# A change to a kernel

A Trainium2 kernel in raw Bass. Each change is traced through the code before it is run; then its result is given, and at the end why.

## The inputs

From the reference program:

~~~python
kernel_name = 'mk_cond_resid_d2_seqx_r2_4dc504'
~~~

The reference program's inputs, by name, type and shape:

~~~text
x: float32 [8, 1024, 512]
itok_B_0_8: int32 [8]
condB_tauraws: float32 [8]
cond_256: float32 [8, 128]
condB_bn2: float32 [8]
cond_1024: float32 [8, 512]
L0_cond_W1: float32 [10, 512, 128]
L0_cond_b1: float32 [10, 128]
L0_cond_W2: float32 [10, 128, 512]
L0_cond_b2: float32 [10, 512]
L0_cond_gamma: float32 [10, 512]
L0_cond_beta: float32 [10, 512]
L1_cond_tau_ctx: float32 []
L1_cond_Wg: float32 [512, 1024]
L1_cond_bg: float32 [512]
L1_cond_Wn1: float32 [128, 512]
L1_cond_bn1: float32 [128]
L1_cond_Wsoma: float32 [512, 512]
L1_cond_bsoma: float32 [512]
L1_cond_Wtemp: float32 [512, 512]
L1_cond_btemp: float32 [512]
L1_cond_Wout: float32 [512, 512]
L1_cond_gamma: float32 [512]
L1_cond_beta: float32 [512]
~~~

## The kernel

This version passes the check below. Parts that the changes do not touch are left out, as marked.

~~~python
import concourse.bass as bass
from concourse import mybir
from contextlib import ExitStack
P = 128
BATCHES, SEQ, C = 8, 1024, 512
A = 128
D = 8
LANGS = 10
TOK = 512
TILES = BATCHES * SEQ // TOK
NB = TOK // P
NC = C // P
L = 32
NI = P // L
NQ = 4
NH = D // NQ
SPANS = TOK // L
LEVELS = 10
EPS = 1e-5
HC = C // 2
PIECES = NB * NH * 2
AT_DBITS = 0
AT_DMASK = AT_DBITS + 5 * L
AT_QBITS = AT_DMASK + L
AT_QMASK = AT_QBITS + 5 * 32
AT_TBITS = AT_QMASK + 32
AT_RBITS = AT_TBITS + 5 * L
AT_IMASK = AT_RBITS + 5
AT_EBITS = AT_IMASK + NI
AT_EMASK = AT_EBITS + 5
BITS = AT_EMASK + D
AL_JD, AL_Q, AL_ROW, AL_CTX = 0, 1, 3, 11
ALS = 12
def cond_resid_kernel(nc, x, xc, ids, w1, w2, b1, b2, g0, be0, wg, wn1, wsoma, wtemp, wout, wn2,
                      bg, g1, be1, cols, taus, bn2, blend, eye, bits, out):
    F = mybir.dt.float32
    R = mybir.dt.float32r
    ALU = mybir.AluOpType
    ACT = mybir.ActivationFunctionType
    AX = mybir.AxisListType
    out_tiles = out.rearrange("b (h t) c -> (b h) t c", t=TOK)
    ctx = ExitStack()
    with ctx:
        def sb(name, shape, dt=F):
            return ctx.enter_context(nc.sbuf_tensor(name, shape, dt))
        def sb_two_ways(name, shape):
            with nc.sbuf_tensor(f"{name}_f", shape, F) as plain:
                pass
            return plain, sb(f"{name}_r", shape, R)
        def bank(name):
            return ctx.enter_context(nc.psum_tensor(name, [P, 512], F))
        def sem(name):
            return ctx.enter_context(nc.semaphore(name))
# ... lines 54 to 58 left out
        Wn1 = [sb("Wn1_hi", [P, NC, A], R), Wn1_lo]
# ... lines 60 to 68 left out
        W1 = sb("W1", [P, NC, A])
        W2_raw, W2_lo = sb_two_ways("W2", [P, C])
        W2 = [sb("W2_hi", [P, C], R), W2_lo]
        b2_row = sb("b2_row", [P, C])
        gamma0_row = sb("gamma0_row", [P, C])
        beta0_row = sb("beta0_row", [P, C])
        ident = sb("ident", [P, P])
        w_qs = sb("w_qs", [P, NH, C])
        w_jd = sb("w_jd", [P, C])
        Epow_raw, Epow_lo = sb_two_ways("Epow", [P, NB, P])
        Epow = [sb("Epow_hi", [P, NB, P], R), Epow_lo]
        Eend_raw, Eend_lo = sb_two_ways("Eend", [P, P])
        Eend = [sb("Eend_hi", [P, P], R), Eend_lo]
        grep = [sb(f"grep_{n}", [P, NI, C]) for n in range(2)]
        x_t = grep[0]
        xT = grep[1]
        x1_back = grep[1]
        hid, hid_lo = sb_two_ways("T_sb0", [P, C])
        T_sb1, hid_hi = sb_two_ways("T_sb1", [P, C])
        T_sb = [hid, T_sb1]
        x1 = [sb(f"x1_{n}", [P, NB, C]) for n in range(2)]
        x1T = [sb(f"x1T_{p}", [P, NC, TOK], R) for p in ("hi", "lo")]
        seq = [sb(f"seq_{p}", [P, NC, TOK], R) for p in ("hi", "lo")]
        Arep = sb("Arep", [P, NB * NI, NH, L])
        Bm = sb("Bm", [P, NB, NI, D])
        g, soma_hi = sb_two_ways("g", [P, NB, C])
        U = sb("U", [P, 4, NI, HC])
        res = U[:, 0:2, :, :].rearrange("p n i c -> p (n i c)").rearrange("p (b c) -> p b c", c=C)
        ema = U[:, 2:4, :, :].rearrange("p n i c -> p (n i c)").rearrange("p (n t) -> p n t", t=TOK)
        m_nat = U[:, 3, NI - 1, 0:NB * D].rearrange("p (b d) -> p b d", d=D)
        m_rep = U[:, 3, NI - 1, 64:64 + NB * NI * NH].rearrange("p (x h) -> p x h", h=NH)
        spare0, V_hi = sb_two_ways("V_hi", [P, C])
        spare1, V_lo = sb_two_ways("V_lo", [P, C])
        V = [V_hi, V_lo]
        soma, soma_lo = sb_two_ways("soma", [P, NC, TOK])
        stats = sb("stats", [P, 16 * NB])
        columns = sb("columns", [P, 11])
        col, alpha_ctx, b1_col = columns[:, 0:9], columns[:, 9:10], columns[:, 10:11]
        Wn2 = sb("Wn2", [P, D])
# ... lines 108 to 114 left out
        g_dram = nc.dram_tensor("g_blocks", [NB, P, C], F, kind="Internal").ap()
        x1_dram = nc.dram_tensor("x1_tiles", [2, P, NB * C], F, kind="Internal").ap()
# ... lines 117 to 139 left out
        ld_xT = sem("ld_xT")
        ld_back = sem("ld_back")
        ld_w1, ld_w2, ld_b2, ld_norm = sem("ld_w1"), sem("ld_w2"), sem("ld_b2"), sem("ld_norm")
# ... lines 143 to 146 left out
        names = {"h": 1, "temp": 4, "n1": 1, "soma": 4, "trx": 4, "tt": 4, "out": 4, "y": 4, "wg": 4,
                 "m": 1, "mrep": 1, "S": 1, "Uused": PIECES // 2, "T": 4, "carry": 1}
        full = {n: sem(f"{n}_full") for n in names}
        blend_spread = sem("blend_spread")
        split_hi = sem("split_hi")
        somahi_ready, w2hi_ready, hidhi_ready = sem("somahi_ready"), sem("w2hi_ready"), sem("hidhi_ready")
        somalo_ready, w2lo_ready, hidlo_ready = sem("somalo_ready"), sem("w2lo_ready"), sem("hidlo_ready")
        h_ready, gate_ready, h1_ready, soma_ready = sem("h_ready"), sem("gate_ready"), sem("h1_ready"), sem("soma_ready")
        msig_ready, sig_ready, x1hi_ready = sem("msig_ready"), sem("sig_ready"), sem("x1hi_ready")
        T_ready, thi_ready, out_copied, emahi_ready = sem("T_ready"), sem("thi_ready"), sem("out_copied"), sem("emahi_ready")
        scaled_ready, carry_ready = sem("scaled_ready"), sem("carry_ready")
        setup_exp = sem("setup_exp")
        split_lo = [sem(f"split_lo{n}") for n in range(6)]
        setup_step = sem("setup_step")
        blend_ready = sem("blend_ready")
        tablehi_ready, tablelo_ready = sem("tablehi_ready"), sem("tablelo_ready")
        Vhi_ready, Vlo_ready, carrylo_ready = sem("Vhi_ready"), sem("Vlo_ready"), sem("carrylo_ready")
        tables_ready = sem("tables_ready")
        sg_ready, ln1_step = sem("sg_ready"), sem("ln1_step")
        y_ready, ln0_step, x1_ready = sem("y_ready"), sem("ln0_step"), sem("x1_ready")
        m_pre, m_ready, Bm_ready, mrep_ready, A_ready = sem("m_pre"), sem("m_ready"), sem("Bm_ready"), sem("mrep_ready"), sem("A_ready")
        pre_ready, g_ready, U_ready, V_ready = sem("pre_ready"), sem("g_ready"), sem("U_ready"), sem("V_ready")
        ema_ready, last_kept, emalo_ready = sem("ema_ready"), sem("last_kept"), sem("emalo_ready")
        x1lo_ready, tlo_ready = sem("x1lo_ready"), sem("tlo_ready")
        last_var, last_centred = sem("last_var"), sem("last_centred")
# ... lines 172 to 175 left out
        def state_rows(tile):
            return slice(0, P - D if tile & 1 else P)
        def earlier_rows(tile):
            return slice(0, P if tile & 1 else P - D)
        def upto(per_tile, tile, j):
            return tile * per_tile + (j + 1)
        def parts_of(k):
            return 0 < k <= TILES, 0 <= k < TILES, 0 <= k + 1 < TILES
        def groups_of(k):
            has_prev, has_cur, has_next = parts_of(k)
            order = []
            if has_prev:
                order += [("temp", k - 1, 0), ("temp", k - 1, 1)]
            if has_next and k != 0:
                order += [("h", k + 1, 0)]
            if has_prev:
                order += [("temp", k - 1, 2), ("temp", k - 1, 3)]
            if has_next:
                order += [("y", k + 1, b) for b in range(NB)]
            if k == -1:
                order += [("h", 1, 0)]
            if has_prev:
                order += [("out", k - 1, b) for b in range(NB)]
            if has_cur:
                order += [("soma", k, 0)] + [("wg", k, b) for b in range(NB)]
                order += [("soma", k, 1), ("soma", k, 2), ("tt", k, 0), ("soma", k, 3)]
                order += [("tt", k, b) for b in range(1, NB)]
            if has_next:
                order += [("trx", k + 1, 2), ("trx", k + 1, 3)]
# ... lines 205 to 209 left out
        def bank_of(name, tile, j):
            return ring[place[name, tile, j] % len(ring)]
        def free_bank(pe, name, tile, j):
            at = place[name, tile, j] - len(ring)
            if at >= 0:
                before, its_tile, its_j = groups[at]
                pe.wait_ge(read_by[before], upto(names[before], its_tile, its_j))
            return bank_of(name, tile, j)
        def spans_of(tile, b):
            return x1[tile & 1] if b == 3 else grep[b % 2]
        def spans_in(tile, b):
            return (grep_in[2], 64 * upto(1, tile, 0)) if b == 3 else (grep_in[b % 2], 64 * upto(2 - b % 2, tile, b // 2))
        def turned_bank(tile, n):
            return Tp[n] if n < 2 else bank_of("trx", tile, n)
        inner_bank = Tp[0]
        block = ctx.enter_context(nc.Block())
        @block.sync
        def _(sp):
            def load_language(batch):
                one = sp.value_load(lang[0:1, batch:batch + 1], min_val=0, max_val=LANGS - 1)
                sp.dma_start(W1[:, :, :], w1[bass.ds(one, 1)].rearrange("a (n p) m -> p (a n) m", p=P)).then_inc(ld_w1, 16)
                sp.dma_start(b1_col, b1[bass.ds(one, 1)].rearrange("a (p m) -> p (a m)", p=P)).then_inc(ld_w1, 16)
                sp.dma_start(W2_raw[:, :], w2[bass.ds(one, 1)].rearrange("a p m -> p (a m)")).then_inc(ld_w2, 16)
                sp.dma_start(b2_row[:, :], b2[bass.ds(one, 1)].to_broadcast([P, C])).then_inc(ld_b2, 16)
                if batch == 0:
                    load_x(0)
                for row, src in ((gamma0_row, g0), (beta0_row, be0)):
                    sp.dma_start(row[:, :], src[bass.ds(one, 1)].to_broadcast([P, C])).then_inc(ld_norm, 16)
            def load_split(n, src):
                sp.dma_start(halves[n][2], src.rearrange("(n p) m -> p n m", p=P)).then_inc(ld_split[n], 16)
            def load_x(tile):
                sp.dma_start(x_t[:, :, :], x[tile].rearrange("(n p) c -> p n c", p=P)).then_inc(ld_x, 16)
            def load_xT(tile):
                sp.dma_start(xT[:, :, :], xc[tile].rearrange("(n p) t -> p n t", p=P)).then_inc(ld_xT, 16)
            def keep_x1(tile):
                sp.wait_ge(x1_ready, upto(4, tile, NB - 1))
                sp.dma_start(x1_dram[tile & 1], x1[tile & 1][:, :, :].rearrange("p b c -> p (b c)")).then_inc(x1_stored, 16)
# ... lines 247 to 266 left out
            def second_loads():
                sp.wait_ge(x1_ready, upto(4, 0, NB - 1))
                load_x(1)
                load_split(4, wtemp)
                load_split(5, wout)
                keep_x1(0)
            def slot(k):
                has_prev, has_cur, has_next = parts_of(k)
                def repeat_spans(b):
                    sp.wait_ge(g_stored[b], 16 * upto(1, k, 0))
                    if b == 2:
                        sp.wait_ge(U_ready, upto(PIECES, k, 3))
                    elif b == 3:
                        sp.wait_ge(g_ready, upto(4, k, b))
                        sp.wait_ge(x1_stored, 16 * upto(1, k, 0))
                    elif b == 0 and has_next:
                        sp.wait_ge(x1_ready, upto(4, k + 1, NB - 1))
                    for q in range(NQ):
                        sp.dma_start(spans_of(k, b)[q * L:(q + 1) * L, :, :],
                                     g_dram[b].rearrange("(i s) c -> s i c", i=NI)).then_inc(spans_in(k, b)[0], 16)
                if has_prev:
                    if has_next:
                        if k & 1:
                            load_language((k + 1) // 2)
                        sp.wait_ge(U_ready, upto(PIECES, k - 1, PIECES // 2 - 1))
                        load_xT(k + 1)
                        sp.wait_ge(U_ready, upto(PIECES, k - 1, 3 * PIECES // 4 - 1))
                        load_x(k + 1)
                        sp.wait_ge(full["h"], upto(1, k + 1, 0))
                    else:
                        sp.wait_ge(U_ready, upto(PIECES, k - 1, PIECES // 2 - 1))
                    sp.dma_start(x1_back[:, :, :].rearrange("p b c -> p (b c)"), x1_dram[(k - 1) & 1]).then_inc(ld_back, 16)
                    for b in range(NB):
# ... lines 300 to 315 left out
        def _(pool):
            def split_low(n):
                hi, lo, raw = halves[n]
                nc.gpsimd.tensor_tensor(lo, raw, hi.bitcast(F), ALU.subtract).then_inc(split_lo[n], 1)
            nc.gpsimd.memset(minus_half, -0.5).then_inc(half_ready, 1)
            pool.wait_ge(half_ready, 1)
            def slot(k):
                has_prev, has_cur, has_next = parts_of(k)
                new = x1[(k + 1) & 1]
                if k == 1:
                    pool.wait_ge(U_ready, upto(PIECES, 0, PIECES - 1))
                    pool.wait_ge(split_hi, 6)
                    split_low(5)
                if has_next:
                    pool.wait_ge(ld_x, 16 * upto(1, k + 1, 0))
                    if k & 1:
                        pool.wait_ge(ld_b2, 16 * ((k + 1) // 2 + 1))
                    if has_prev:
                        pool.wait_ge(U_ready, upto(PIECES, k - 1, PIECES - 1))
                        pool.wait_ge(x1_stored, 16 * upto(1, k - 1, 0))
                    for b in range(NB):
                        nc.gpsimd.tensor_tensor(new[:, b, :], x_t[:, b, :], b2_row[:, :], ALU.add).then_inc(xb2_ready, 1)
                    if k & 1:
                        pool.wait_ge(ld_norm, 32 * ((k + 1) // 2 + 1))
                    elif k == 0:
                        pool.wait_ge(y_ready, upto(4, 1, NB - 1))
                    for b in range(NB):
                        pool.wait_ge(xb2_ready, upto(4, k + 1, b))
                        nc.gpsimd.tensor_tensor(x_t[:, b, :], x_t[:, b, :], beta0_row[:, :], ALU.add).then_inc(xbeta_ready, 1)
                if has_prev:
                    pool.wait_ge(ld_back, 16 * upto(1, k - 1, 0))
                    if k == 1:
                        pool.wait_ge(ld_rows, 16 * 4)
                    for b in range(NB):
                        nc.gpsimd.tensor_tensor(x1_back[:, b, :], x1_back[:, b, :], beta1_row[:, :], ALU.add).then_inc(x1b_ready, 1)
                if has_next:
                    pool.wait_ge(ln0_step, upto(13, k + 1, 8))
                    nc.gpsimd.tensor_tensor(rstd0, rstd0, minus_half, ALU.pow).then_inc(rstd0_ready, 1)
                    if not has_cur:
                        pool.wait_ge(split_hi, 2)
                        pool.wait_ge(x1_ready, upto(4, 0, NB - 1))
                        split_low(1)
                if has_prev and not has_cur:
                    for b in range(NB):
                        pool.wait_ge(last_var, b + 1)
                        nc.gpsimd.tensor_tensor(rstd1[:, b:b + 1], rstd1[:, b:b + 1], minus_half[:, b:b + 1],
                                                ALU.pow).then_inc(rstd1_ready, 1)
                elif has_prev:
                    pool.wait_ge(ln1_step, upto(13, k - 1, 8))
                    nc.gpsimd.tensor_tensor(rstd1, rstd1, minus_half, ALU.pow).then_inc(rstd1_ready, 1)
                    for b in range(NB):
                        pool.wait_ge(scaled_ready, upto(4, k - 1, b))
                        pool.wait_ge(x1b_ready, upto(4, k - 1, b))
                        nc.gpsimd.tensor_tensor(res[:, b, :], res[:, b, :], x1_back[:, b, :], ALU.add).then_inc(res_ready, 1)
            for k in range(-1, TILES + 1):
                slot(k)
        @block.scalar
        def _(act):
            def split(n):
                act.wait_ge(ld_split[n], 16)
                hi, lo, raw = halves[n]
                nc.scalar.activation(hi, raw, ACT.Identity).then_inc(split_hi, 1)
            def slot(k):
                has_prev, has_cur, has_next = parts_of(k)
                def soma_gelu(e):
                    act.wait_ge(full["soma"], upto(4, k, e))
                    nc.scalar.activation(soma[:, e, :], bank_of("soma", k, e)[:, :], ACT.Gelu,
                                         bias=col[:, 1 + e:2 + e]).then_inc(soma_ready, 1)
                def hidden_high(tile):
                    act.wait_ge(full["h"], upto(1, tile, 0))
                    ps = bank_of("h", tile, 0)
                    nc.scalar.activation(ps[:, :], ps[:, :], ACT.Relu, bias=b1_col).then_inc(h_ready, 1)
                    act.wait_ge(h_ready, upto(1, tile, 0))
                    if tile == 1:
                        act.wait_ge(full["y"], upto(4, 0, NB - 1))
                    nc.scalar.activation(hid_hi[:, :], ps[:, :], ACT.Identity).then_inc(hidhi_ready, 1)
                def x1_high(n):
                    act.wait_ge(full["trx"], upto(4, k + 1, n))
                    nc.scalar.activation(x1T[0][:, n, :], turned_bank(k + 1, n)[:, :], ACT.Identity).then_inc(x1hi_ready, 1)
                def trace_high(b):
                    act.wait_ge(full["tt"], upto(4, k, b))
                    nc.scalar.activation(seq[0][:, :, b * P:(b + 1) * P],
                                         bank_of("tt", k, b)[:, :].rearrange("p (n t) -> p n t", n=NC),
                                         ACT.Identity).then_inc(thi_ready, 1)
                def soma_gated(e):
                    ps = bank_of("temp", k - 1, e)
                    act.wait_ge(full["temp"], upto(4, k - 1, e))
                    nc.scalar.activation(ps[:, :], ps[:, :], ACT.Sigmoid, bias=col[:, 5 + e:6 + e]).then_inc(gate_ready, 1)
                    act.wait_ge(sg_ready, upto(4, k - 1, e))
                    nc.scalar.activation(soma_hi[:, e, :], ps[:, :], ACT.Identity).then_inc(somahi_ready, 1)
                if has_prev:
                    soma_gated(0)
                    soma_gated(1)
                if has_next:
                    if k & 1:
                        act.wait_ge(ld_w2, 16 * ((k + 1) // 2 + 1))
                        nc.scalar.activation(W2[0][:, :], W2_raw[:, :], ACT.Identity).then_inc(w2hi_ready, 1)
                    if k != 0:
                        hidden_high(k + 1)
                if has_prev:
                    soma_gated(2)
                    soma_gated(3)
                if has_cur:
                    for n in range(NC):
                        act.wait_ge(ema_ready, upto(4, k, n))
                        nc.scalar.activation(seq[0][:, n, :], ema[:, n, :], ACT.Identity).then_inc(emahi_ready, 1)
                    nc.scalar.activation(ema_last, ema[:, :, TOK - 1], ACT.Identity).then_inc(last_kept, 1)
                    act.wait_ge(full["n1"], upto(1, k, 0))
                    nc.scalar.activation(hid[:, :], inner_bank[:, :], ACT.Gelu, bias=col[:, 0:1]).then_inc(h1_ready, 1)
                if has_prev and has_cur:
                    for b in range(NB):
                        act.wait_ge(full["out"], upto(4, k - 1, b))
                        nc.scalar.activation(res[:, b, :], bank_of("out", k - 1, b)[:, :], ACT.Identity).then_inc(out_copied, 1)
                if has_prev and has_cur:
                    act.wait_ge(rstd1_ready, upto(1, k - 1, 0))
                    for b in range(NB):
                        act.wait_ge(ln1_step, upto(13, k - 1, 9 + b))
                        nc.scalar.activation(res[:, b, :], res[:, b, :], ACT.Identity, scale=rstd1[:, b:b + 1]).then_inc(scaled_ready, 1)
                if has_cur:
                    soma_gelu(0)
                def store_spans(b):
                    act.wait_ge(g_ready, upto(4, k, b))
                    nc.scalar.dma_start(g_dram[b], g[:, b, :]).then_inc(g_stored[b], 16)
                def open_gate(b):
                    act.wait_ge(pre_ready, upto(4, k, b))
                    nc.scalar.activation(g[:, b, :], g[:, b, :], ACT.Sigmoid).then_inc(sig_ready, 1)
                def states_high():
                    rows = state_rows(k)
                    act.wait_ge(V_ready, upto(1, k, 0))
                    nc.scalar.activation(V_hi[rows, :], smp[rows, :], ACT.Identity).then_inc(Vhi_ready, 1)
                def trace(b):
                    act.wait_ge(full["T"], upto(4, k, b))
                    nc.scalar.activation(T_sb[b % 2][:, :], Tp[b % 2][:, :], ACT.Identity).then_inc(T_ready, 1)
                if has_cur:
                    if k == 0:
                        split(4)
                        split(5)
                    open_gate(0)
                    act.wait_ge(m_pre, upto(1, k, 0))
                    nc.scalar.activation(m_nat, m_nat, ACT.Sigmoid).then_inc(msig_ready, 1)
                    if k == 0:
                        act.wait_ge(tables_ready, 1)
                        nc.scalar.activation(Epow[0][:, :, :], Epow_raw[:, :, :], ACT.Identity).then_inc(tablehi_ready, 1)
                        nc.scalar.activation(Eend[0][:, :], Eend_raw[:, :], ACT.Identity).then_inc(tablehi_ready, 1)
                    store_spans(0)
                    for b in range(1, NB):
# ... lines 462 to 473 left out
                    if not k & 1:
                        act.wait_ge(full["carry"], k // 2 + 1)
                        nc.scalar.activation(V_hi[96:128, :], smp[96:128, :], ACT.Identity).then_inc(carry_ready, 1)
                    if has_next:
                        soma_gelu(3)
# ... lines 479 to 488 left out
                if has_next:
                    for n in range(NC):
                        x1_high(n)
            act.wait_ge(ld_small, 96)
            nc.scalar.activation(alpha[:, 0, :], alpha[:, 0, :], ACT.Exp).then_inc(setup_exp, 1)
            act.wait_ge(blend_ready, 1)
            nc.scalar.activation(blend_c, blend_c, ACT.Exp).then_inc(setup_exp, 1)
            act.wait_ge(blend_spread, 1)
            for hh in range(NH):
                nc.scalar.activation(w_qs[:, hh, :], Tp[hh][:, :], ACT.Identity)
            nc.scalar.activation(w_jd[:, :], smp[:, :], ACT.Identity).then_inc(setup_exp, 1)
            for k in range(-1, TILES + 1):
                slot(k)
        @block.vector
        def _(dve):
            steps = [0]
            def link(ins):
                steps[0] += 1
                ins.then_inc(setup_step, 1)
                dve.wait_ge(setup_step, steps[0])
            V_ = nc.vector
            def split(n):
                dve.wait_ge(split_hi, n + 1)
                hi, lo, raw = halves[n]
                V_.tensor_tensor(lo, raw, hi.bitcast(F), ALU.subtract).then_inc(split_lo[n], 1)
            def small_tables():
                dve.wait_ge(ld_small, 96)
                link(V_.tensor_reduce(blend_s, blend_c, AX.X, ALU.max))
                V_.tensor_tensor(blend_c, blend_c, blend_s.unsqueeze(2).to_broadcast([P, NC, D]), ALU.subtract).then_inc(blend_ready, 1)
                dve.wait_ge(setup_exp, 1)
                link(V_.tensor_scalar(alpha[:, 0, :], alpha[:, 0, :], 1.0, None, ALU.add))
# ... lines 520 to 534 left out
                def bits_at(at, width):
                    return con[:, at:at + 5 * width].rearrange("p (n t) -> p n t", n=5)
# ... lines 537 to 570 left out
            def slot(k):
# ... lines 572 to 574 left out
                def x1_low(n):
                    dve.wait_ge(x1hi_ready, upto(4, k + 1, n))
                    V_.tensor_tensor(x1T[1][:, n, :], turned_bank(k + 1, n)[:, :], x1T[0][:, n, :].bitcast(F),
                                     ALU.subtract).then_inc(x1lo_ready, 1)
                def context(n):
                    if n == 0:
                        if has_cur:
                            dve.wait_ge(full["Uused"], upto(PIECES // 2, k, 6))
                        else:
                            dve.wait_ge(blend_spread, 1)
                    V_.tensor_tensor_scan(ema[:, n, :], alpha_ctx.to_broadcast([P, TOK]), turned_bank(k + 1, n)[:, :],
                                          0.0 if odd else ema_last[:, n:n + 1], ALU.mult, ALU.add).then_inc(ema_ready, 1)
                def trace_low(b):
                    dve.wait_ge(thi_ready, upto(4, k, b))
                    at = slice(b * P, (b + 1) * P)
                    V_.tensor_tensor(seq[1][:, :, at], bank_of("tt", k, b)[:, :].rearrange("p (n t) -> p n t", n=NC),
                                     seq[0][:, :, at].bitcast(F), ALU.subtract).then_inc(tlo_ready, 1)
                def soma_gated(e):
                    dve.wait_ge(gate_ready, upto(4, k - 1, e))
                    ps = bank_of("temp", k - 1, e)
                    V_.tensor_tensor(ps[:, :], ps[:, :], soma[:, e, :], ALU.mult).then_inc(sg_ready, 1)
                    dve.wait_ge(somahi_ready, upto(4, k - 1, e))
                    V_.tensor_tensor(soma_lo[:, e, :], ps[:, :], soma_hi[:, e, :].bitcast(F),
                                     ALU.subtract).then_inc(somalo_ready, 1)
                def hidden_low(tile):
                    dve.wait_ge(hidhi_ready, upto(1, tile, 0))
                    V_.tensor_tensor(hid_lo[:, :], bank_of("h", tile, 0)[:, :], hid_hi[:, :].bitcast(F),
                                     ALU.subtract).then_inc(hidlo_ready, 1)
                def context_low():
                    for n in range(NC):
                        dve.wait_ge(emahi_ready, upto(4, k, n))
                        V_.tensor_tensor(seq[1][:, n, :], ema[:, n, :], seq[0][:, n, :].bitcast(F), ALU.subtract).then_inc(emalo_ready, 1)
                if has_prev:
                    soma_gated(0)
                    soma_gated(1)
                if has_next:
                    if k & 1:
                        dve.wait_ge(w2hi_ready, (k + 1) // 2 + 1)
                        V_.tensor_tensor(W2[1][:, :], W2_raw[:, :], W2[0][:, :].bitcast(F),
                                         ALU.subtract).then_inc(w2lo_ready, 1)
                    if k != 0:
                        hidden_low(k + 1)
                if has_prev:
                    soma_gated(2)
                    soma_gated(3)
                def output_statistics(b):
                    dve.wait_ge(out_copied, upto(4, k - 1, b))
                    V_.bn_stats(stats1[:, b, :], res[:, b, :]).then_inc(ln1_step, 1)
                def output_centred():
                    for b in range(NB):
                        dve.wait_ge(ln1_step, upto(13, k - 1, b))
                        V_.bn_aggr(mv1[:, b, :], stats1[:, b, :]).then_inc(ln1_step, 1)
                    dve.wait_ge(ln1_step, upto(13, k - 1, 7))
                    V_.tensor_scalar(rstd1, mv1[:, :, 1], EPS, None, ALU.add).then_inc(ln1_step, 1)
                    for b in range(NB):
                        V_.scalar_tensor_tensor(res[:, b, :], res[:, b, :], mv1[:, b, 0:1], gamma1_row[:, :],
                                                ALU.subtract, ALU.mult).then_inc(ln1_step, 1)
                def last_output_centred(b):
                    ps = bank_of("out", k - 1, b)
                    at = 13 * (k - 1) + 2 * b
                    dve.wait_ge(full["out"], upto(4, k - 1, b))
                    V_.bn_stats(stats1[:, b, :], ps[:, :]).then_inc(ln1_step, 1)
                    dve.wait_ge(ln1_step, at + 1)
                    V_.bn_aggr(mv1[:, b, :], stats1[:, b, :]).then_inc(ln1_step, 1)
                    dve.wait_ge(ln1_step, at + 2)
                    V_.tensor_scalar(rstd1[:, b:b + 1], mv1[:, b, 1:2], EPS, None, ALU.add).then_inc(last_var, 1)
                    V_.scalar_tensor_tensor(res[:, b, :], ps[:, :], mv1[:, b, 0:1], gamma1_row[:, :],
                                            ALU.subtract, ALU.mult).then_inc(last_centred, 1)
                def last_output(b):
                    dve.wait_ge(rstd1_ready, TILES - 1 + b + 1)
                    dve.wait_ge(last_centred, b + 1)
                    dve.wait_ge(x1b_ready, upto(4, k - 1, b))
                    V_.scalar_tensor_tensor(res[:, b, :], res[:, b, :], rstd1[:, b:b + 1], x1_back[:, b, :],
                                            ALU.mult, ALU.add).then_inc(res_ready, 1)
# ... lines 649 to 657 left out
                def input_sum(b):
                    dve.wait_ge(full["y"], upto(4, k + 1, b))
                    dve.wait_ge(xb2_ready, upto(4, k + 1, b))
                    V_.tensor_tensor(new[:, b, :], bank_of("y", k + 1, b)[:, :], new[:, b, :], ALU.add).then_inc(y_ready, 1)
                def input_statistics():
                    for b in range(NB):
                        dve.wait_ge(y_ready, upto(4, k + 1, b))
                        V_.bn_stats(stats0[:, b, :], new[:, b, :]).then_inc(ln0_step, 1)
                    for b in range(NB):
                        dve.wait_ge(ln0_step, upto(13, k + 1, b))
                        V_.bn_aggr(mv0[:, b, :], stats0[:, b, :]).then_inc(ln0_step, 1)
                    dve.wait_ge(ln0_step, upto(13, k + 1, 7))
                    V_.tensor_scalar(rstd0, mv0[:, :, 1], EPS, None, ALU.add).then_inc(ln0_step, 1)
                def input_centred(b):
                    if b == 0 and k & 1:
                        dve.wait_ge(ld_norm, 32 * ((k + 1) // 2 + 1))
                    V_.scalar_tensor_tensor(new[:, b, :], new[:, b, :], mv0[:, b, 0:1], gamma0_row[:, :],
                                            ALU.subtract, ALU.mult).then_inc(ln0_step, 1)
                def layer_input(b):
                    if b == 0:
                        dve.wait_ge(rstd0_ready, upto(1, k + 1, 0))
                    dve.wait_ge(ln0_step, upto(13, k + 1, 9 + b))
                    dve.wait_ge(xbeta_ready, upto(4, k + 1, b))
                    V_.scalar_tensor_tensor(new[:, b, :], new[:, b, :], rstd0[:, b:b + 1], x_t[:, b, :],
                                            ALU.mult, ALU.add).then_inc(x1_ready, 1)
# ... lines 683 to 725 left out
                def gate_logits(b):
                    dve.wait_ge(full["wg"], upto(4, k, b))
                    V_.tensor_tensor(g[:, b, :], bank_of("wg", k, b)[:, :], bg_row[:, :], ALU.add).then_inc(pre_ready, 1)
                def gated(b):
                    dve.wait_ge(sig_ready, upto(4, k, b))
                    V_.tensor_tensor(g[:, b, :], g[:, b, :], x1[odd][:, b, :], ALU.mult).then_inc(g_ready, 1)
                def span_states():
                    rows = state_rows(k)
                    dve.wait_ge(full["S"], upto(1, k, 0))
                    V_.tensor_tensor(smp[rows, :], smp[rows, :], w_jd[rows, :], ALU.mult).then_inc(V_ready, 1)
                def states_low():
                    rows = state_rows(k)
                    dve.wait_ge(Vhi_ready, upto(1, k, 0))
                    V_.tensor_tensor(V_lo[rows, :], smp[rows, :], V_hi[rows, :].bitcast(F), ALU.subtract).then_inc(Vlo_ready, 1)
                def carry_low():
                    dve.wait_ge(carry_ready, k // 2 + 1)
                    V_.tensor_tensor(V_lo[96:128, :], smp[96:128, :], V_hi[96:128, :].bitcast(F),
                                     ALU.subtract).then_inc(carrylo_ready, 1)
                if has_cur:
# ... lines 745 to 760 left out
                    V_.tensor_tensor(Bm[:, :, :, :], m_nat.unsqueeze(2).to_broadcast([P, NB, NI, D]),
                                     Rpow[:, :, :].unsqueeze(1).to_broadcast([P, NB, NI, D]), ALU.mult).then_inc(Bm_ready, 1)
                    if k == 0:
                        for b in range(NB):
# ... lines 765 to 767 left out
                    V_.tensor_copy(m_rep.rearrange("p (b i) h -> p b i h", b=NB),
                                   smp[:, 32:32 + NI * NB * NH].rearrange("p (i b h) -> p b i h", i=NI, b=NB)).then_inc(mrep_ready, 1)
                    gated(1)
                    dve.wait_ge(mrep_ready, upto(1, k, 0))
# ... lines 772 to 775 left out
                    if k == 0:
                        split(4)
                        dve.wait_ge(tablehi_ready, 2)
                        V_.tensor_tensor(Epow[1][:, :, :], Epow_raw[:, :, :], Epow[0][:, :, :].bitcast(F),
                                         ALU.subtract).then_inc(tablelo_ready, 1)
                        V_.tensor_tensor(Eend[1][:, :], Eend_raw[:, :], Eend[0][:, :].bitcast(F),
                                         ALU.subtract).then_inc(tablelo_ready, 1)
                    dve.wait_ge(A_ready, upto(1, k, 0))
                    products(0, 0, 0)
# ... lines 785 to 822 left out
        def _(pe):
            def product(dst, lhsT, rhs, steps, signal):
                for n in range(steps):
                    last = nc.tensor.matmul(dst, lhsT(n), rhs(n), start=(n == 0), stop=(n == steps - 1))
                last.then_inc(full[signal], 1)
            def split_product(dst, lhsT, rhs, steps, begin=0, first=True, final=True):
                for n in range(begin, steps):
                    for m, (a, b) in enumerate(((0, 0), (0, 1), (1, 0))):
                        last = nc.tensor.matmul(dst, lhsT(a, n), rhs(b, n), start=(first and n == begin and m == 0),
                                                stop=(final and n == steps - 1 and m == 2))
                return last
            def slot(k):
# ... lines 835 to 841 left out
                        if has_cur:
                            pe.wait_ge(T_ready, upto(4, k, NB - 1))
                        else:
                            pe.wait_ge(setup_exp, 3)
                    if n == 0:
                        pe.wait_ge(x1_ready, upto(4, k + 1, NB - 1))
                    for b in range(NB):
                        last = nc.tensor.transpose(ps[:, b * P:(b + 1) * P], x1[odd ^ 1][:, b, n * P:(n + 1) * P], ident[:, :])
                    last.then_inc(full["trx"], 1)
                def hidden(tile):
                    ps = free_bank(pe, "h", tile, 0)
                    pe.wait_ge(ld_xT, 16 * upto(1, tile, 0))
                    if tile % 2 == 0:
                        pe.wait_ge(ld_w1, 32 * (tile // 2 + 1))
                    product(ps[:, :], lambda n: W1[:, n, :], lambda n: xT[:, n, :], NC, "h")
                def temporal_gate(e):
                    ps = free_bank(pe, "temp", k - 1, e)
                    if e == 0:
                        pe.wait_ge(tlo_ready, upto(4, k - 1, NB - 1))
                        if k == 1:
                            pe.wait_ge(split_lo[4], 1)
                    at = slice(e * P, (e + 1) * P)
                    split_product(ps[:, :], lambda a, n: Wtemp[a][:, n, at], lambda a, n: seq[a][:, n, :],
                                  NC).then_inc(full["temp"], 1)
                def soma_begun(e):
                    ps = free_bank(pe, "soma", k, e)
                    at = slice(e * P, (e + 1) * P)
                    split_product(ps[:, :], lambda a, n: Wsoma[a][:, n, at], lambda a, n: x1T[a][:, n, :],
                                  NC // 2, final=False)
                def soma_ended(e):
                    at = slice(e * P, (e + 1) * P)
                    split_product(bank_of("soma", k, e)[:, :], lambda a, n: Wsoma[a][:, n, at], lambda a, n: x1T[a][:, n, :],
                                  NC, begin=NC // 2, first=False).then_inc(full["soma"], 1)
                def soma_of(e):
                    soma_begun(e)
                    soma_ended(e)
                if has_prev:
                    temporal_gate(0)
                    temporal_gate(1)
                if has_next and k != 0:
                    hidden(k + 1)
                if has_prev:
                    temporal_gate(2)
                    temporal_gate(3)
                if has_next:
                    pe.wait_ge(hidlo_ready, upto(1, k + 1, 0))
                    if odd:
                        pe.wait_ge(w2lo_ready, (k + 1) // 2 + 1)
                    halves_of_h = (hid_hi, hid_lo)
                    for b in range(NB):
                        ps = free_bank(pe, "y", k + 1, b)
                        split_product(ps[:, :], lambda a, n: halves_of_h[a][:, b * P:(b + 1) * P],
                                      lambda a, n: W2[a][:, :], 1).then_inc(full["y"], 1)
                if k == -1:
                    hidden(1)
                if has_cur:
                    pe.wait_ge(ema_ready, upto(4, k, 0))
                    if k == 0:
                        pe.wait_ge(split_lo[0], 1)
                    pe.wait_ge(x1lo_ready, upto(4, k, NC - 1))
                    split_product(inner_bank[:, :], lambda a, n: Wn1[a][:, n, :], lambda a, n: x1T[a][:, n, :],
                                  NC).then_inc(full["n1"], 1)
                gated = (soma_hi, soma_lo)
                def output_begun(b, steps):
                    ps = free_bank(pe, "out", k - 1, b)
                    return split_product(ps[:, :], lambda a, n: gated[a][:, n, b * P:(b + 1) * P],
                                         lambda a, n: Wout[a][:, n, :], steps, final=(steps == NC))
                def output_ended(b):
                    split_product(bank_of("out", k - 1, b)[:, :], lambda a, n: gated[a][:, n, b * P:(b + 1) * P],
                                  lambda a, n: Wout[a][:, n, :], NC, begin=NC - 1, first=False).then_inc(full["out"], 1)
                if has_prev and not has_cur:
                    pe.wait_ge(somalo_ready, upto(4, k - 1, NC - 2))
                    output_begun(0, NC - 1)
                    output_begun(1, NC - 1)
# ... lines 916 to 920 left out
                elif has_prev:
                    pe.wait_ge(somalo_ready, upto(4, k - 1, NC - 1))
                    if k == 1:
                        pe.wait_ge(split_lo[5], 1)
                    for b in range(NB):
                        output_begun(b, NC).then_inc(full["out"], 1)
                def value_gate(b):
                    ps = free_bank(pe, "wg", k, b)
                    at = slice(b * P, (b + 1) * P)
                    split_product(ps[:, :], lambda a, n: x1T[a][:, n, at], lambda a, n: Wg[a][:, n, :], NC, final=False)
                    if b == 0:
                        pe.wait_ge(emalo_ready, upto(4, k, NC - 1))
                        if k == 0:
                            pe.wait_ge(split_lo[3], 1)
                    split_product(ps[:, :], lambda a, n: seq[a][:, n, at], lambda a, n: Wg[a][:, NC + n, :], NC,
                                  first=False).then_inc(full["wg"], 1)
# ... lines 937 to 949 left out
                def spread_modulation():
                    pe.wait_ge(m_ready, upto(1, k, 0))
                    for i in range(NI):
                        for q in range(NQ):
                            last = nc.tensor.matmul(smp[q * L:(q + 1) * L, 32 + 8 * i:40 + 8 * i], ident[:, i * L:(i + 1) * L],
                                                    U[:, 3, NI - 1, q:NB * D:NQ], start=True, stop=True)
                    last.then_inc(full["mrep"], 1)
                def span_states():
                    pe.wait_ge(Bm_ready, upto(1, k, 0))
                    pe.wait_ge(mrep_ready, upto(1, k, 0))
                    pe.wait_ge(g_ready, upto(4, k, NB - 1))
                    for b in range(NB):
                        last = nc.tensor.matmul(smp[b * 32:(b + 1) * 32, :], Bm[:, b, :, :].rearrange("p i d -> p (i d)"),
                                                g[:, b, :], start=True, stop=True)
                    last.then_inc(full["S"], 1)
                def within_spans(b, hh):
# ... lines 966 to 972 left out
                    for c in range(2):
                        n = 4 * b + 2 * hh + c
                        pe.wait_ge(U_ready, upto(PIECES, k, n))
                        at = slice(c * HC, (c + 1) * HC)
                        for i in range(NI):
                            last = nc.tensor.matmul(Tp[b % 2][i * L:(i + 1) * L, at], Arep[:, b * NI + i, hh, :],
                                                    U[:, (n + 2) % 4, i, :], start=(hh == 0 and c == 0), stop=False)
                    last.then_inc(full["Uused"], 1)
                def from_before(b):
                    rows = earlier_rows(k)
                    if b == 0 and k == 0:
                        pe.wait_ge(tablelo_ready, 2)
                    pe.wait_ge(Vlo_ready, upto(1, k, 0))
                    for m, (a, c) in enumerate(((0, 0), (0, 1), (1, 0))):
                        last = nc.tensor.matmul(Tp[b % 2][:, :], Epow[a][rows, b, :], V[c][rows, :], start=False, stop=(m == 2))
                    last.then_inc(full["T"], 1)
                def tile_state():
                    for m, (a, c) in enumerate(((0, 0), (0, 1), (1, 0))):
                        last = nc.tensor.matmul(smp[:, :], Eend[a][:, :], V[c][:, :], start=(m == 0), stop=(m == 2))
                    last.then_inc(full["carry"], 1)
                def trace_by_channels(b):
                    ps = free_bank(pe, "tt", k, b)
                    pe.wait_ge(T_ready, upto(4, k, b))
                    for n in range(NC):
                        last = nc.tensor.transpose(ps[:, n * P:(n + 1) * P], T_sb[b % 2][:, n * P:(n + 1) * P], ident[:, :])
                    last.then_inc(full["tt"], 1)
# ... lines 999 to 1057 left out
    def bits(at, n):
        n = np.clip(n, 0, 31)
        for k in range(5):
            con[:, at + 32 * k:at + 32 * (k + 1)] = (n >> k) & 1
# ... lines 1062 to 1076 left out
def kernel(x, itok_B_0_8, condB_tauraws, cond_256, condB_bn2, cond_1024, L0_cond_W1, L0_cond_b1, L0_cond_W2,
# ... lines 1078 to 1106 left out
    args = {n: nc.dram_tensor(f"in_{n}", a.shape, mybir.dt.from_np(a.dtype), kind="ExternalInput").ap()
            for n, a in arrays.items()}
    out = nc.dram_tensor("out", (BATCHES, SEQ, C), mybir.dt.float32, kind="ExternalOutput").ap()
# ... lines 1110 to 1113 left out
~~~

## The check

Each version is built for the chip and then run in the instruction-level simulator with its race detector on. The run must end, and the outputs must be finite and agree with the reference within bounds. A version can fail by a data race, a semaphore race, a deadlock, NaN or inf, wrong values, a read of memory that it has not written, or a refusal by the build. The simulator fills memory that was never written with NaN and refuses most reads of bytes that still belong to an earlier tile. The race detector takes semaphore waits and drains, with what follows from them, as order. Queue order serves between TensorE's matmuls and transposes, except in the row-tile case below; on another engine it does not order a compute instruction's write after an earlier compute instruction's read, whatever the distance. It also counts as data races, when nothing orders them, two engines on one PSUM bank and 32-partition quadrant, reads included; two matmuls from different row tiles of one tiling mode into one bank and quadrant; and two Pool instructions in which different Q7 cores both read or both write the same 16 partitions, the cores being counted from each operand's start partition. A wait on an engine's compute instruction covers its earlier compute instructions. Most reads of SBUF or PSUM bytes last written under another tensor's name are refused, padding included.

## Change 1, to the kernel above

~~~diff
--- before.py
+++ after.py
@@ -79,7 +79,8 @@
         Epow = [sb("Epow_hi", [P, NB, P], R), Epow_lo]
         Eend_raw, Eend_lo = sb_two_ways("Eend", [P, P])
         Eend = [sb("Eend_hi", [P, P], R), Eend_lo]
-        grep = [sb(f"grep_{n}", [P, NI, C]) for n in range(2)]
+        grep_1, xT_lo = sb_two_ways("grep_1", [P, NI, C])
+        grep = [sb("grep_0", [P, NI, C]), grep_1]
         x_t = grep[0]
         xT = grep[1]
         x1_back = grep[1]
@@ -89,10 +90,12 @@
         x1 = [sb(f"x1_{n}", [P, NB, C]) for n in range(2)]
         x1T = [sb(f"x1T_{p}", [P, NC, TOK], R) for p in ("hi", "lo")]
         seq = [sb(f"seq_{p}", [P, NC, TOK], R) for p in ("hi", "lo")]
-        Arep = sb("Arep", [P, NB * NI, NH, L])
+        Arep, W1_parts = sb_two_ways("Arep", [P, NB * NI, NH, L])
+        W1_split = W1_parts[:, :, :, :].rearrange("p x h t -> p (x h t)").rearrange("p (a n m) -> p a n m", a=2, n=NC)
         Bm = sb("Bm", [P, NB, NI, D])
         g, soma_hi = sb_two_ways("g", [P, NB, C])
-        U = sb("U", [P, 4, NI, HC])
+        U, U_rounded = sb_two_ways("U", [P, 4, NI, HC])
+        xT_hi = U_rounded[:, 0:2, :, :].rearrange("p n i c -> p (n i c)").rearrange("p (b c) -> p b c", c=C)
         res = U[:, 0:2, :, :].rearrange("p n i c -> p (n i c)").rearrange("p (b c) -> p b c", c=C)
         ema = U[:, 2:4, :, :].rearrange("p n i c -> p (n i c)").rearrange("p (n t) -> p n t", t=TOK)
         m_nat = U[:, 3, NI - 1, 0:NB * D].rearrange("p (b d) -> p b d", d=D)
@@ -156,6 +159,8 @@
         T_ready, thi_ready, out_copied, emahi_ready = sem("T_ready"), sem("thi_ready"), sem("out_copied"), sem("emahi_ready")
         scaled_ready, carry_ready = sem("scaled_ready"), sem("carry_ready")
         setup_exp = sem("setup_exp")
+        w1hi_ready, xThi_ready = sem("w1hi_ready"), sem("xThi_ready")
+        w1lo_ready, xTlo_ready = sem("w1lo_ready"), sem("xTlo_ready")
         split_lo = [sem(f"split_lo{n}") for n in range(6)]
         setup_step = sem("setup_step")
         blend_ready = sem("blend_ready")
@@ -185,11 +190,9 @@
             has_prev, has_cur, has_next = parts_of(k)
             order = []
             if has_prev:
-                order += [("temp", k - 1, 0), ("temp", k - 1, 1)]
+                order += [("temp", k - 1, e) for e in range(NC)]
             if has_next and k != 0:
                 order += [("h", k + 1, 0)]
-            if has_prev:
-                order += [("temp", k - 1, 2), ("temp", k - 1, 3)]
             if has_next:
                 order += [("y", k + 1, b) for b in range(NB)]
             if k == -1:
@@ -326,6 +329,14 @@
                     pool.wait_ge(U_ready, upto(PIECES, 0, PIECES - 1))
                     pool.wait_ge(split_hi, 6)
                     split_low(5)
+                if has_next and k >= 1:
+                    pool.wait_ge(w1hi_ready, k)
+                    nc.gpsimd.tensor_tensor(W1_split[:, 1, :, :], W1[:, :, :], W1_split[:, 0, :, :].bitcast(F),
+                                            ALU.subtract).then_inc(w1lo_ready, 1)
+                    for n in range(NC):
+                        pool.wait_ge(xThi_ready, upto(4, k - 1, n))
+                        nc.gpsimd.tensor_tensor(xT_lo[:, n, :], xT[:, n, :], xT_hi[:, n, :].bitcast(F),
+                                                ALU.subtract).then_inc(xTlo_ready, 1)
                 if has_next:
                     pool.wait_ge(ld_x, 16 * upto(1, k + 1, 0))
                     if k & 1:
@@ -403,24 +414,31 @@
                     nc.scalar.activation(ps[:, :], ps[:, :], ACT.Sigmoid, bias=col[:, 5 + e:6 + e]).then_inc(gate_ready, 1)
                     act.wait_ge(sg_ready, upto(4, k - 1, e))
                     nc.scalar.activation(soma_hi[:, e, :], ps[:, :], ACT.Identity).then_inc(somahi_ready, 1)
+                if has_next and k >= 1:
+                    act.wait_ge(full["Uused"], upto(PIECES // 2, k - 1, PIECES // 2 - 1))
+                    if k & 1:
+                        act.wait_ge(ld_w1, 32 * ((k + 1) // 2 + 1))
+                    nc.scalar.activation(W1_split[:, 0, :, :], W1[:, :, :], ACT.Identity).then_inc(w1hi_ready, 1)
+                    act.wait_ge(ld_xT, 16 * upto(1, k + 1, 0))
+                    for n in range(NC):
+                        nc.scalar.activation(xT_hi[:, n, :], xT[:, n, :], ACT.Identity).then_inc(xThi_ready, 1)
                 if has_prev:
-                    soma_gated(0)
-                    soma_gated(1)
+                    for e in range(NC):
+                        soma_gated(e)
                 if has_next:
                     if k & 1:
                         act.wait_ge(ld_w2, 16 * ((k + 1) // 2 + 1))
                         nc.scalar.activation(W2[0][:, :], W2_raw[:, :], ACT.Identity).then_inc(w2hi_ready, 1)
                     if k != 0:
                         hidden_high(k + 1)
-                if has_prev:
-                    soma_gated(2)
-                    soma_gated(3)
                 if has_cur:
                     for n in range(NC):
                         act.wait_ge(ema_ready, upto(4, k, n))
                         nc.scalar.activation(seq[0][:, n, :], ema[:, n, :], ACT.Identity).then_inc(emahi_ready, 1)
                     nc.scalar.activation(ema_last, ema[:, :, TOK - 1], ACT.Identity).then_inc(last_kept, 1)
                     act.wait_ge(full["n1"], upto(1, k, 0))
+                    if has_next:
+                        act.wait_ge(full["y"], upto(4, k + 1, NB - 1))
                     nc.scalar.activation(hid[:, :], inner_bank[:, :], ACT.Gelu, bias=col[:, 0:1]).then_inc(h1_ready, 1)
                 if has_prev and has_cur:
                     for b in range(NB):
@@ -612,11 +630,11 @@
                         dve.wait_ge(w2hi_ready, (k + 1) // 2 + 1)
                         V_.tensor_tensor(W2[1][:, :], W2_raw[:, :], W2[0][:, :].bitcast(F),
                                          ALU.subtract).then_inc(w2lo_ready, 1)
-                    if k != 0:
-                        hidden_low(k + 1)
                 if has_prev:
                     soma_gated(2)
                     soma_gated(3)
+                if has_next and k != 0:
+                    hidden_low(k + 1)
                 def output_statistics(b):
                     dve.wait_ge(out_copied, upto(4, k - 1, b))
                     V_.bn_stats(stats1[:, b, :], res[:, b, :]).then_inc(ln1_step, 1)
@@ -851,9 +869,22 @@
                 def hidden(tile):
                     ps = free_bank(pe, "h", tile, 0)
                     pe.wait_ge(ld_xT, 16 * upto(1, tile, 0))
-                    if tile % 2 == 0:
-                        pe.wait_ge(ld_w1, 32 * (tile // 2 + 1))
-                    product(ps[:, :], lambda n: W1[:, n, :], lambda n: xT[:, n, :], NC, "h")
+                    if tile < 2:
+                        if tile == 0:
+                            pe.wait_ge(ld_w1, 32)
+                        product(ps[:, :], lambda n: W1[:, n, :], lambda n: xT[:, n, :], NC, "h")
+                    else:
+                        pe.wait_ge(w1lo_ready, tile - 1)
+                        pe.wait_ge(xTlo_ready, upto(4, tile - 2, NC - 1))
+                        split_product(ps[:, :], lambda a, n: W1_split[:, a, n, :], lambda a, n: (xT_hi, xT_lo)[a][:, n, :],
+                                      NC).then_inc(full["h"], 1)
+                def modulation_begun():
+                    pe.wait_ge(ema_ready, upto(4, k, 0))
+                    if k == 0:
+                        pe.wait_ge(split_lo[0], 1)
+                    pe.wait_ge(x1lo_ready, upto(4, k, NC - 1))
+                    split_product(inner_bank[:, :], lambda a, n: Wn1[a][:, n, :], lambda a, n: x1T[a][:, n, :],
+                                  NC).then_inc(full["n1"], 1)
                 def temporal_gate(e):
                     ps = free_bank(pe, "temp", k - 1, e)
                     if e == 0:
@@ -876,13 +907,12 @@
                     soma_begun(e)
                     soma_ended(e)
                 if has_prev:
-                    temporal_gate(0)
-                    temporal_gate(1)
+                    for e in range(NC):
+                        temporal_gate(e)
                 if has_next and k != 0:
                     hidden(k + 1)
-                if has_prev:
-                    temporal_gate(2)
-                    temporal_gate(3)
+                if has_prev and has_cur:
+                    modulation_begun()
                 if has_next:
                     pe.wait_ge(hidlo_ready, upto(1, k + 1, 0))
                     if odd:
@@ -894,13 +924,8 @@
                                       lambda a, n: W2[a][:, :], 1).then_inc(full["y"], 1)
                 if k == -1:
                     hidden(1)
-                if has_cur:
-                    pe.wait_ge(ema_ready, upto(4, k, 0))
-                    if k == 0:
-                        pe.wait_ge(split_lo[0], 1)
-                    pe.wait_ge(x1lo_ready, upto(4, k, NC - 1))
-                    split_product(inner_bank[:, :], lambda a, n: Wn1[a][:, n, :], lambda a, n: x1T[a][:, n, :],
-                                  NC).then_inc(full["n1"], 1)
+                if has_cur and not has_prev:
+                    modulation_begun()
                 gated = (soma_hi, soma_lo)
                 def output_begun(b, steps):
                     ps = free_bank(pe, "out", k - 1, b)
~~~

### Trace

1. The diff, hunk by hunk.
 - grep_1 becomes a two-name buffer with an R view `xT_lo`; grep_0 stays plain.
 - Arep gains an R view `W1_split` [P, 2, 4, 128]; U gains an R view `xT_hi` over U[:, 0:2].
 - Four new semaphores: `w1hi_ready`, `xThi_ready`, `w1lo_ready`, `xTlo_ready`.
 - `groups_of`: the four temp groups come first, then h.
 - Pool, k >= 1 with a next tile: writes W1_split[:, 1] and xT_lo.
 - Scalar: writes W1_split[:, 0] and xT_hi, then all four `soma_gated`, then W2 high, then `hidden_high`; a wait on full["y"] is added before the Gelu into `hid`.
 - Vector: `hidden_low` moves after `soma_gated(2)` and `soma_gated(3)`.
 - Tensor: `hidden` is split for tile >= 2; the n1 product becomes `modulation_begun`, run before y when there is a previous tile; four temporal gates come first.

2. Shapes and space. Arep holds 16*2*32 = 1024 floats per partition and W1_split 2*4*128 = 1024. U[:, 0:2] holds 2*4*256 = 2048, and xT_hi is 4*512 = 2048. `sb_two_ways` frees the plain tensor before taking the R one, so the views add no bytes. Four semaphores are added to those named in the printed lines, which are below the 256 on the core, of which some are reserved.

3. Are the new operands legal? Pool's subtractions read and write SBUF only. Scalar writes R from fp32, as `split` does. TensorE reads `W1_split[:, a, n, :]` and `(xT_hi, xT_lo)[a][:, n, :]`, 128 by 128 and 128 by 512, and writes one bank. All legal.

4. Is W1_split written over a live Arep? Scalar waits `full["Uused"], upto(PIECES // 2, k - 1, PIECES // 2 - 1)`: for k = 1 that is 8, for k = 14 it is 112, the last product of tile k-1. Arep's readers have ended. Arep for tile k is written by Vector later in slot k, after `hidden_low(k + 1)`, which follows `hidhi_ready`, which follows full["h"]. So W1_split's reads are over, and Arep is rewritten under its own name before it is read.

5. Is xT_hi over U[:, 0:2] safe? The same Uused wait covers the last reads of U. `res` is next written by Scalar after full["out"], which TensorE issues after h; Pool's reads of xT_hi come before h through `xTlo_ready`. The names also close: `res` is written under U's plain name before it is read. `ema` uses U[:, 2:4], which is disjoint.

6. Who writes xT before Scalar reads it? `load_xT(k + 1)`, and Scalar waits `ld_xT, 16 * upto(1, k + 1, 0)`: 48 at k = 1, after three loads. Pool's xT_lo is an exact in-place subtraction, each trip after `xThi_ready` for its n. The later x1_back load waits full["h"], so it cannot overwrite grep_1 early.

7. Counts. `w1hi_ready` rises once per slot from k = 1, and Pool waits for k. TensorE waits `w1lo_ready, tile - 1`: tile 2 needs 1, tile 15 needs 14. xThi: upto(4, 0, 3) = 4 at k = 1. ld_w1 at k = 1 needs 64, after two languages. At the next language load, sync has already waited full["h"] in the preceding slot, for odd k >= 3; at k = 1 it has waited x1_ready of tile 1, which follows h(1). W1's readers are done.

8. Does the Gelu into `hid` overwrite hid_lo while y reads it? n1 now comes before y for k >= 1, so full["n1"] no longer covers y. The added `act.wait_ge(full["y"], upto(4, k + 1, NB - 1))` closes it. At k = 0, y(1) is issued before n1, so that wait is met.

9. inner_bank, Tp[0], earlier: `modulation_begun` still waits ema_ready(k, 0) and x1lo_ready(k, 3), the readers of the transposed tile in that bank. Lines 205 to 209, which hold read_by, are left out; `place` presumably follows `groups_of`, whose new order matches TensorE's issue order temp 0 to 3, h, y.

10. Now the reordered Scalar and Vector queues at k = 1. Scalar's order is: W1 high, xT_hi, soma_gated(0), (1), (2), (3), then `act.wait_ge(ld_w2, ...)` and the W2 high copy with `.then_inc(w2hi_ready, 1)`, then hidden_high(2). Vector's order is: soma_gated(0), (1), then, under `if k & 1`, `dve.wait_ge(w2hi_ready, (k + 1) // 2 + 1)` and W2 low, then soma_gated(2), (3), then hidden_low(2). The diff moved only `hidden_low`; the W2 low block stayed between pairs (0, 1) and (2, 3). Can both proceed?

11. With numbers. w2hi_ready is raised at odd k. In Python -1 & 1 is 1, so slot -1 gives 1 and slot 0 gives none. At k = 1 Vector waits for (1 + 1) // 2 + 1 = 2, which needs Scalar's W2 copy of slot 1. That copy sits behind Scalar's soma_gated(2), which executes `act.wait_ge(sg_ready, upto(4, 0, 2))`, that is 3.

12. sg_ready is raised only by Vector's soma_gated in the printed lines: e = 0 gives 1, e = 1 gives 2. The third comes from Vector's soma_gated(2), behind the wait for w2hi_ready >= 2. So Scalar holds at sg_ready >= 3 with value 2, and Vector holds at w2hi_ready >= 2 with value 1. Each waits for an instruction later in the other's own queue. Could another increment free it? Sites elsewhere would break the exact counts used, and Pool or TensorE signal neither in printed lines.

13. Did the old order avoid this? Scalar did soma_gated(0), (1), then the W2 copy, then hidden_high, then (2), (3), matching Vector's order. Merging the loop on Scalar moved the W2 copy past (2) and (3) without moving Vector's W2 block. Even k skips the W2 block, so the cycle first closes at k = 1.

14. Is anything met earlier? Slots -1 and 0 use the old plain product for tiles 0 and 1; their only new wait is the y wait of step 8, which is met. In slot 1 the new W1 and xT accesses are ordered by steps 4 to 7. Left-out parts of `slot` cannot be judged, but the cycle lies wholly in printed lines.

15. Forecast: certain on every schedule, the run stops in slot 1 with Scalar waiting on sg_ready and Vector on w2hi_ready. No race or wrong value was found ahead of it. A deadlock is expected.

Verdict before the run: it deadlocks (chance of passing: 3 in 100).

### Result

The version deadlocked.

~~~text
DeadlockException: Deadlock detected!
simulate(): machine quiescent with 24 timeline(s) still parked — deadlock:
  core 0 I-1017: parked on SemWait { wait: SyncWait { sync_type: semaphore, id: 183, ant_name: Some("ln0_step"), wait_mode: sem_ge_imm, wait_value: Some(35), wait_reg: None }, receive_overhead_ns: 35 }
  core 0 I-166: parked on SemWait { wait: SyncWait { sync_type: semaphore, id: 204, ant_name: Some("res_ready"), wait_mode: sem_ge_imm, wait_value: Some(1), wait_reg: None }, receive_overhead_ns: 0 }
  core 0 I-1803: parked on SemWait { wait: SyncWait { sync_type: semaphore, id: 180, ant_name: Some("sg_ready"), wait_mode: sem_ge_imm, wait_value: Some(3), wait_reg: None }, receive_overhead_ns: 8 }
[cut]
~~~

## Trying a fix

Steps 10 to 12 found it: the message parks I-1803 on sg_ready at 3, Scalar's soma_gated(2) in slot 1, while Vector sits at w2hi_ready >= 2. Vector's W2 block must follow soma_gated(3), matching Scalar's merged loop; Scalar's order then stays as the change made it.

~~~diff
--- before.py
+++ after.py
@@ -626,4 +626,7 @@
                     soma_gated(0)
                     soma_gated(1)
+                if has_prev:
+                    soma_gated(2)
+                    soma_gated(3)
                 if has_next:
                     if k & 1:
@@ -631,9 +634,6 @@
                         V_.tensor_tensor(W2[1][:, :], W2_raw[:, :], W2[0][:, :].bitcast(F),
                                          ALU.subtract).then_inc(w2lo_ready, 1)
-                if has_prev:
-                    soma_gated(2)
-                    soma_gated(3)
-                if has_next and k != 0:
-                    hidden_low(k + 1)
+                    if k != 0:
+                        hidden_low(k + 1)
                 def output_statistics(b):
                     dve.wait_ge(out_copied, upto(4, k - 1, b))
~~~

Vector now raises sg_ready to 4 before it waits for w2hi_ready, so Scalar reaches the W2 copy and then hidden_high. TensorE needs w2lo_ready and hidlo_ready first at y, after all four temporal gates. No count or allocation changes. The remaining risk is a fault that the deadlock hid: a race on the shared buffers, or bank reuse set by the left-out ring lines. The printed waits appear to cover both. Chance of passing: 85 in 100.

The patched version passed the check.

The run confirms that the deadlock is gone and that no second fault stood behind it in the simulator; the patched version was not run on a chip. The patch cures the fault: it only moves Vector's W2 low block behind `soma_gated(3)`, with no wait added and no part of the change undone. It gives up the early place of that block in Vector's queue. Putting Scalar's W2 copy between `soma_gated(1)` and `soma_gated(2)` would also match the orders.

## Why change 1 failed

The rule comes from the Trainium skill's PSUM page: ScalarE and VectorE queues are strict FIFO, so an instruction behind a parked wait cannot raise the count that frees it. Before the change, both queues placed their W2 work between the same two pairs of gates, and that shared order kept the waits acyclic. A chip would therefore hang too (not run).

The trace in hindsight. Steps 10 to 12 decided it, and they hold. The half that concerns Vector's wait follows from the printed code, and the patched version's pass bears it out.

Step 4's "Arep for tile k is written by Vector later in slot k" rests on left-out lines, and step 9's "`place` presumably follows `groups_of`" is a guess. Step 2's semaphore total counts only printed names. The patched version keeps those edits and passes, which shows that they bring no fault in the build or in the simulator. Step 14 is wrong in one detail, which does not touch the verdict: `hidden(0)` and `hidden(1)` both run in slot -1, and slot 0 runs no `hidden`.

To carry over. When a change reorders work in one engine's queue, as when calls are merged into a loop across another block, compare the new order with the partner engine's: if each in-order queue waits on something that the other holds behind its own wait, the pair deadlocks. Check the first slot in which a conditional block such as `if k & 1` runs together with those calls.
